# A change to a kernel

A Trainium2 kernel in Tile. Each change is traced through the code before it is run; then its result is given, and at the end why.

## The inputs

The reference program's inputs, by name, type and shape:

~~~text
L0_attn_u: float32 [8, 512, 256]
L0_attn_in_proj_w: float32 [1552, 256]
L0_attn_conv_w: float32 [1024, 1, 4]
L0_attn_conv_b: float32 [1024]
L0_attn_dt_bias: float32 [8]
L0_attn_A_log: float32 [8]
L0_attn_D: float32 [8]
L0_attn_fc_D_w: float32 [8, 512]
L0_attn_norm_w: float32 [512]
L0_attn_out_proj_w: float32 [256, 512]
L0_ffn_Wr: float32 [256, 8]
L0_ffn_br: float32 [8]
L0_ffn_W1: float32 [8, 256, 1024]
L0_ffn_b1: float32 [8, 1024]
L0_ffn_W2: float32 [8, 1024, 256]
L0_ffn_b2: float32 [8, 256]
L1_attn_Wq: float32 [256, 256]
L1_attn_Wk: float32 [256, 256]
L1_attn_Wv: float32 [256, 256]
L1_attn_Wo: float32 [256, 256]
L1_attn_W_down_kv: float32 [256, 64]
L1_attn_W_up_k: float32 [64, 256]
L1_attn_W_up_v: float32 [64, 256]
L1_ffn_router_w: float32 [8, 256]
L1_ffn_router_b: float32 [8]
L1_ffn_experts_inter: float32 [7, 256, 1024]
L1_ffn_experts_out: float32 [7, 1024, 256]
~~~

## The kernel

This version passes the check below. Parts that the changes do not touch are left out, as marked.

~~~python
from contextlib import ExitStack
import concourse.bass as bass
import concourse.tile as tile
from concourse import mybir
from concourse._compat import with_exitstack
from concourse.masks import make_identity
FP = mybir.dt.float32
I32 = mybir.dt.int32
AF = mybir.ActivationFunctionType
ALU = mybir.AluOpType
AX = mybir.AxisListType
PSUM = bass.MemoryType.PSUM
DRAM = bass.MemoryType.DRAM
P = 128
B, S, DM = 8, 512, 256
NT = B * S
NTILE = NT // P
TPB = S // P
KC = DM // P
EPS = 1e-5
DI, NH, HD, DS = 512, 8, 64, 128
HC = DI // P
NXBC = 8
NE, FF = 8, 1024
FC = FF // P
NBLK = (NT + NE * (P - 1)) // P
CAP = NT // NE
NE1 = NE - 1
NSLOT1 = NE1 * CAP
HALF = CAP // 2
# ... lines 31 to 36 left out
def bc(ap, axis, shape):
    return ap.unsqueeze(axis).to_broadcast(shape)
@with_exitstack
def tile_kernel(ctx: ExitStack, tc: tile.TileContext, t, out: bass.AP):
    nc = tc.nc
    V, A, G, T, Y = nc.vector, nc.scalar, nc.gpsimd, nc.tensor, nc.sync
    const = ctx.enter_context(tc.tile_pool(name="const", bufs=1))
    dram = ctx.enter_context(tc.tile_pool(name="dram", bufs=1, space=DRAM))
    def ctile(name, shape, dtype=FP, pool=None):
        return (pool or const).tile(shape, dtype, name=name, tag=name)
    def load(name, shape, pool=None):
        w = ctile("w_" + name, shape, pool=pool)
        Y.dma_start(out=w, in_=t[name])
        return w
# ... lines 51 to 69 left out
    G.iota(iota_b, pattern=[[1, NBLK]], base=0, channel_multiplier=0, allow_small_or_imprecise_dtypes=True)
    zero = ctile("zero", [P, DM])
    G.memset(zero, 0.0)
    xd0 = dram.tile([NBLK * P, DM], FP, name="xd0", tag="xd0")
    yd0 = dram.tile([NBLK * P, DM], FP, name="yd0", tag="yd0")
    xd1 = dram.tile([NSLOT1, DM], FP, name="xd1", tag="xd1")
    yd1 = dram.tile([NSLOT1 + 1, DM], FP, name="yd1", tag="yd1")
    x1 = dram.tile([NT, DM], FP, name="x1", tag="x1")
    xtd = dram.tile([B, P, KC, S], FP, name="xtd", tag="xtd")
    exd = dram.tile([B, 2, NH, S], FP, name="exd", tag="exd")
# ... lines 80 to 92 stand in the diff
            for c in range(TPB):
                st = pool.tile([P, 6], FP, name="st", tag="st", bufs=4)
                V.bn_stats(st, x[:, c, :])
                V.bn_aggr(mv[:, c, :], st)
            ve = pool.tile([P, TPB], FP, name="ve", tag="ve")
            V.tensor_scalar(ve, mv[:, :, 1], EPS, None, ALU.add)
            rs = rsqrt(pool, ve, [P, TPB])
            for c in range(TPB):
                V.tensor_scalar(
                    xn[:, b * TPB + c, :], x[:, c, :], mv[:, c, 0:1], rs[:, c : c + 1], ALU.subtract, ALU.mult
# ... lines 103 to 113 stand in the diff
                        pp[:, c, :], xT[:, k, c * P : (c + 1) * P], w_proj[:, k, :],
                        start=(k == 0), stop=(k == KC - 1),
                    )
            V.tensor_copy(proj[:, b * TPB : (b + 1) * TPB, :], pp)
    def rsqrt(pool, v, shape):
        sq = pool.tile(shape, FP, name="rq_s", tag="rq_s")
        A.activation(sq, v, AF.Sqrt)
        r = pool.tile(shape, FP, name="rq_r", tag="rq_r")
        V.reciprocal(r, sq)
        h = pool.tile(shape, FP, name="rq_h", tag="rq_h")
# ... lines 124 to 129 left out
    def softmax_experts(pool, logits, bias):
# ... lines 131 to 137 left out
        V.reciprocal(m, m)
        V.tensor_tensor(pr, pr, bc(m, 2, E3), ALU.mult)
        return pr
    def first_max(pool, pr, tag):
        m = pool.tile([P, NTILE], FP, name="fm_m" + tag, tag="fm_m" + tag)
        V.tensor_reduce(m, pr, AX.X, ALU.max)
        oh = pool.tile(E3, FP, name="fm_o" + tag, tag="fm_o" + tag)
        V.tensor_tensor(oh, pr, bc(m, 2, E3), ALU.is_equal)
        V.tensor_tensor(oh, oh, bc(iota_e, 1, E3), ALU.mult)
        i = pool.tile([P, NTILE], FP, name="fm_i" + tag, tag="fm_i" + tag)
# ... lines 148 to 158 stand in the diff
        cum = total
        sh = 1
        while sh < NTILE:
            nxt = pool.tile(E3, FP, name="rk_c", tag="rk_c", bufs=2)
            V.tensor_copy(nxt[:, 0:sh, :], cum[:, 0:sh, :])
            V.tensor_tensor(nxt[:, sh:, :], cum[:, sh:, :], cum[:, : NTILE - sh, :], ALU.add)
            cum = nxt
            sh *= 2
        rank = pool.tile(E3, FP, name="rk_r", tag="rk_r")
        V.tensor_tensor(rank, cum, total, ALU.subtract)
        V.tensor_tensor(rank, rank, pre.rearrange("p (t e) -> p t e", e=NE), ALU.add)
        n = pool.tile([P, NE], FP, name="rk_n", tag="rk_n")
        V.tensor_copy(n, cum[:, NTILE - 1, :])
        return rank, n
    def slots_of(pool, oh, where, tag):
        pick = pool.tile(E3, FP, name="so_p", tag="so_p")
        V.tensor_tensor(pick, oh, where, ALU.mult)
        s = pool.tile([P, NTILE], FP, name="so_s" + tag, tag="so_s" + tag)
        V.tensor_reduce(s, pick, AX.X, ALU.add)
# ... lines 178 to 203 stand in the diff
    slot0 = l0c.tile([P, NTILE], I32, name="slot0", tag="slot0")
# ... lines 205 to 236 stand in the diff
        V.tensor_reduce(nb, over, AX.X, ALU.add)
        end = big.tile([P, NE], FP, name="end", tag="end")
        V.tensor_copy(end, nb)
        for e in range(1, NE):
            V.tensor_tensor(end[:, e : e + 1], end[:, e : e + 1], end[:, e - 1 : e], ALU.add)
        first = big.tile([P, NE], FP, name="first", tag="first")
        V.tensor_tensor(first, end, nb, ALU.subtract)
        V.tensor_scalar(first, first, float(P), None, ALU.mult)
        V.tensor_tensor(rank, rank, bc(first, 1, E3), ALU.add)
        V.tensor_copy(slot0, slots_of(big, oh, rank, "a"))
        B3 = [P, NBLK, NE - 1]
        past = big.tile(B3, FP, name="past", tag="past")
        V.tensor_tensor(past, bc(end[:, : NE - 1], 1, B3), bc(iota_b, 2, B3), ALU.is_le)
        be = big.tile([P, NBLK], FP, name="be", tag="be")
        V.tensor_reduce(be, past, AX.X, ALU.add)
        V.tensor_scalar(be, be, float(P), pidx, ALU.mult, ALU.add)
        V.tensor_copy(w_idx, be)
        for i in range(NTILE):
            G.indirect_dma_start(
# ... lines 256 to 319 stand in the diff
                w = e2.tile([P, n], FP, name=name, tag=name, bufs=bufs)
                G.indirect_dma_start(
                    out=w, out_offset=None, in_=t[name], bounds_check=NE * P - 1, oob_is_err=False,
                    in_offset=bass.IndirectOffsetOnAxis(ap=w_idx[:, j : j + 1], axis=0),
                )
                got.append(w)
            return got
        def blocks():
            got = fetch(0)
            for j in range(NBLK):
                xd, w1, w2, b12 = got
# ... lines 331 to 342 stand in the diff
                        f = half * FC // 2 + i
                        for k in range(KC):
                            T.matmul(
                                hp[:, i, :], w1[:, k * FF + f * P : k * FF + (f + 1) * P],
                                xdT[:, k * P : (k + 1) * P], start=(k == 0), stop=(k == KC - 1),
# ... lines 348 to 354 stand in the diff
                    yield
                yp = bank("y_ps", [P, DM], "e")
                for f in range(FC):
                    T.matmul(
                        yp, hT[f // 4][:, f % 4, :], w2[:, f * DM : (f + 1) * DM], start=(f == 0), stop=(f == FC - 1)
# ... lines 360 to 362 left out
                yo = e2.tile([P, DM], FP, name="yo", tag="yo")
                V.tensor_tensor(yo, yp, b12[:, FC:], ALU.add)
                Y.dma_start(out=yd0[j * P : (j + 1) * P, :], in_=yo)
                yield
# ... lines 367 to 375 stand in the diff
                    bounds_check=NBLK * P - 1, oob_is_err=False,
                )
                held.append((i, xi, yg))
                yield
                if i:
                    add(*held.pop(0))
            add(*held.pop(0))
        def add(i, xi, yg):
            V.scalar_tensor_tensor(xi, yg, gate[:, i : i + 1], xi, ALU.mult, ALU.add)
            Y.dma_start(out=x1[i * P : (i + 1) * P, :], in_=xi)
        class Batch:
            def __init__(self, b):
                self.b = b
            def load(self):
                self.xT = p2.tile([P, KC, S], FP, name="xT", tag="xT")
                Y.dma_start(out=self.xT, in_=xtd[self.b])
            def project(self, o):
                pj = bank("pj", [P, S])
                for k in range(KC):
                    T.matmul(
                        pj, w_in[:, k, o * P : (o + 1) * P], self.xT[:, k, :], start=(k == 0), stop=(k == KC - 1)
                    )
                return pj
            def conv(self, q, out_):
# ... lines 400 to 420 stand in the diff
                    T.matmul(fp, fcd[:, k, :], self.x[:, k, :], start=(k == 0), stop=(k == HC - 1))
# ... lines 422 to 433 stand in the diff
                    V.scalar_tensor_tensor(y[:, to], x[:, of], d_rep[:, k : k + 1], y[:, to], ALU.mult, ALU.add)
            def tokens(self, c):
                if c == 0:
                    self.xdt, self.b_tok = {}, {}
                i, cols = self.b * TPB + c, slice(c * P, (c + 1) * P)
                xp = bank("xp", [P, DI])
                for k in range(HC):
                    T.transpose(xp[:, k * P : (k + 1) * P], self.x[:, k, cols], ident)
                for d in range(2):
                    xdt = self.xdt[c, d] = p2.tile([P, DI], FP, name="xdt", tag="xdt", bufs=8)
                    V.tensor_tensor(heads(xdt), heads(xp), bc(dt[:, i, d * NH : (d + 1) * NH], 2, HP), ALU.mult)
                bp = bank("bp", [P, 2, P])
                need = [d for d in range(2) if c != (TPB - 1, 0)[d]]
                for d in need:
                    T.transpose(bp[:, d, :], self.bc[:, 2 * d, cols], ident)
                bt = self.b_tok[c] = p2.tile([P, 2, P], FP, name="b_tok", tag="b_tok", bufs=5)
                A.copy(bt[:, need[0] : need[-1] + 1, :], bp[:, need[0] : need[-1] + 1, :])
            def z_part(self, o):
                if o == 0:
                    self.z = p1.tile([P, HC, S], FP, name="z", tag="z")
# ... lines 454 to 462 stand in the diff
                    V.scalar_tensor_tensor(y, y, 0.5, self.z[:, k, :], ALU.mult, ALU.mult)
                    A.activation(self.z[:, k, :], y, AF.Square)
            def squares(self):
                ps = bank("ss", [P, S])
                for k in range(HC):
                    T.matmul(ps[32 * k : 32 * k + 32, :], ones[:, :32], self.z[:, k, :], start=True, stop=True)
                self.ss = row("ssr")
                A.copy(self.ss, ps)
            def scale(self):
                ps = bank("sm", [P, TPB])
# ... lines 473 to 477 left out
            def output(self, c):
# ... lines 479 to 487 left out
        class Chunk:
# ... lines 489 to 494 left out
            def prepare(self):
                d = self.d
                self.au = p1.tile(H3, FP, name="au", tag="au")
                G.tensor_tensor(
                    self.au, bc(da[:, self.i, d * NH : (d + 1) * NH], 2, H3), bc(MSK[d], 1, H3), ALU.mult
                )
                if not self.first:
                    self.ex = p2.tile([P, HC, P], FP, name="ex", tag="ex", bufs=3)
                    for i in range(2):
                        Y.dma_start(
                            out=self.ex[HD * i : HD * (i + 1), :, :],
                            in_=bc(exd[self.b, d, i::2, self.cols], 0, [HD, HC, P]),
                        )
            def segments(self):
                seg = psum.tile(H3, FP, name="seg", tag="seg", bufs=1)
                for g in range(2):
                    T.matmul(
                        seg[:, g * 4 : (g + 1) * 4, :].rearrange("p h l -> p (h l)"), LOW[self.d],
                        self.au[:, g * 4 : (g + 1) * 4, :].rearrange("p h l -> p (h l)"), start=True, stop=True,
                    )
                self.mt = p2.tile(H3, FP, name="mt", tag="mt")
                A.activation(self.mt, seg, AF.Exp)
            def pairs(self, batch):
                self.bt = batch
                self.cT = batch.bc[:, 1 + 2 * self.d, self.cols]
                cb = bank("cb", [P, P], "s")
                T.matmul(cb, batch.bc[:, 2 * self.d, self.cols], self.cT, start=True, stop=True)
                self.cbm = p2.tile([P, P], FP, name="cbm", tag="cbm")
                V.tensor_tensor(self.cbm, cb, MSK[self.d], ALU.mult)
                self.xdt = batch.xdt[self.c, self.d]
                if not self.last:
                    self.xdd = p2.tile([P, DI], FP, name="xdd", tag="xdd")
                    G.tensor_tensor(
                        heads(self.xdd), heads(self.xdt), bc(dec_tok[:, self.d, self.i, :], 2, HP), ALU.mult
                    )
            def weigh(self):
                V.tensor_tensor(self.mt, self.mt, bc(self.cbm, 1, H3), ALU.mult)
            def inside(self):
# ... lines 533 to 540 left out
                lo = 1 if self.c * P + sh < 0 else 0
                hi = P - 1 if (self.c + 1) * P + sh > S else P
# ... lines 543 to 554 left out
            def behind(self):
                if self.last:
                    return
                sp = bank("sp", [P, DI], "s")
                T.matmul(sp, self.bt.b_tok[self.c][:, self.d, :], self.xdd, start=True, stop=True)
                st = state[self.d]
                if self.first:
                    A.copy(st, sp)
                else:
                    d = self.d
                    G.tensor_tensor(
                        heads(st), heads(st), bc(dec_all[:, self.i, d * NH : (d + 1) * NH], 2, HP), ALU.mult
# ... lines 567 to 576 stand in the diff
                work = []
                def put(of, name, *args):
                    if of:
                        work.append(lambda: getattr(of, name)(*args))
                if j == 0:
                    put(now, "tokens", 1), put(now, "tokens", 2), put(past, "gate")
# ... lines 583 to 589 stand in the diff
                    put(now, "z_part", 1), put(next_, "bc_part", 1), put(now, "z_part", 2)
                elif j == 6:
                    put(next_, "bc_part", 2), put(now, "z_part", 3), put(next_, "bc_part", 3)
                else:
                    if b + 2 < B:
# ... lines 595 to 618 stand in the diff
                    if next(rows, "end") == "end":
                        if batch_done < B - 1:
                            for _ in range(1):
                                if gathered[0] < TPB * batch_done:
                                    next(late, None)
                                    gathered[0] += 1
            gathered = [0]
            for n in range(N):
# ... lines 627 to 645 stand in the diff
                if ahead:
# ... lines 647 to 664 stand in the diff
            last.scale()
            for c in range(TPB):
                last.output(c)
            for _ in rows:
                pass
            for _ in late:
                pass
    l0.close()
    res = ctx.enter_context(tc.tile_pool(name="res", bufs=1))
# ... lines 674 to 676 left out
        Y.dma_start(out=x_sb[:, b * TPB : (b + 1) * TPB, :], in_=rows_of(x1, b))
    l1c = ctx.enter_context(tc.tile_pool(name="l1c", bufs=1))
    w_r = load("w_r", [P, KC, NE], l1c)
# ... lines 680 to 686 left out
    Y.dma_start(out=hv[:DL, :, :AD], in_=t["w_uv"])
# ... lines 688 to 691 left out
    A.activation(band, band, AF.Abs)
    A.activation(band, band, AF.Exp, scale=-DECAY)
    slot1 = [l1c.tile([P, NTILE], I32, name=f"slot1{k}", tag=f"slot1{k}") for k in range(2)]
    wsel = [l1c.tile([P, NTILE], FP, name=f"wsel{k}", tag=f"wsel{k}") for k in range(2)]
    xn = xs.enter_context(tc.tile_pool(name="x1", bufs=1, side="right")).tile(
        [P, NTILE, DM], FP, name="xn1", tag="xn1"
    )
    with tc.tile_pool(name="r1", bufs=2) as pool, tc.tile_pool(name="r1b", bufs=1) as big, tc.tile_pool(
# ... lines 700 to 708 stand in the diff
        rest = big.tile(E3, FP, name="rest", tag="rest")
        V.tensor_scalar(rest, oh1, -2.0, None, ALU.mult)
        V.tensor_tensor(rest, rest, pr, ALU.add)
        m2, oh2 = first_max(big, rest, "b")
        mask = big.tile(E3, FP, name="mask", tag="mask")
        for m, oh in ((m1, oh1), (m2, oh2)):
            pos = big.tile([P, NTILE], FP, name="pos", tag="pos")
# ... lines 716 to 722 stand in the diff
        V.tensor_scalar(valid, rank, float(CAP), None, ALU.is_lt)
        G.memset(valid[:, :, NE1 : NE1 + 1], 0.0)
        base = big.tile([P, NE], FP, name="base", tag="base")
        V.tensor_scalar(base, iota_e, float(CAP), float(NE * CAP - NSLOT1), ALU.mult, ALU.add)
        V.tensor_tensor(rank, rank, bc(base, 1, E3), ALU.add)
        for k, (m, oh) in enumerate(((m1, oh1), (m2, oh2))):
            V.tensor_tensor(oh, oh, valid, ALU.mult)
            sl = slots_of(big, oh, rank, "k")
            V.tensor_scalar(sl, sl, float(NSLOT1), None, ALU.add)
            V.tensor_copy(slot1[k], sl)
            V.tensor_copy(wsel[k], slots_of(big, oh, pr, "w"))
        for i in range(NTILE):
            xi = x_sb[:, i, :]
# ... lines 736 to 741 left out
    with tc.tile_pool(name="a1", bufs=1) as p1, tc.tile_pool(name="a2", bufs=2) as p2, tc.tile_pool(
        name="ap", bufs=1, space=PSUM
    ) as psum, ExitStack() as es:
        def bank(name, shape):
            return psum.tile(shape, FP, name=name, tag="bank", bufs=1)
        w_kv = p1.tile([P, KC, DL], FP, name="w_kv", tag="w_kv")
        w_kt = p2.tile([P, KC, DM], FP, name="w_kt", tag="qT", bufs=6)
        Y.dma_start(out=w_kt, in_=t["w_kt"])
        w_vt = p2.tile([P, KC, DM], FP, name="w_vt", tag="kT", bufs=6)
        Y.dma_start(out=w_vt, in_=t["w_vt"])
        w_dn = p1.tile([P, KC, DL], FP, name="w_dn", tag="w_dn")
        Y.dma_start(out=w_dn, in_=t["w_dn"])
# ... lines 754 to 759 left out
        def expert_rows(e, half):
            at = slice(e * CAP + half * HALF, e * CAP + (half + 1) * HALF)
            xd = e2.tile([P, 2, DM], FP, name="e_xd", tag="e_rows")
# ... lines 763 to 768 left out
        def experts():
            w1, xd = expert_w1(0), expert_rows(0, 0)
            for e in range(NE1):
                w2 = e1.tile([P, FC, DM], FP, name="e_w2", tag="e_w2")
                Y.dma_start(out=w2, in_=t["eo"][e])
                for half in range(2):
                    at = slice(e * CAP + half * HALF, e * CAP + (half + 1) * HALF)
                    xdT = e1.tile([P, KC, HALF], FP, name="e_xdT", tag="e_xdT")
                    tp = bank("e_tp", [P, KC, HALF])
# ... lines 778 to 782 left out
                    hT = e1.tile([P, FC, HALF], FP, name="e_hT", tag="e_hT")
# ... lines 784 to 791 left out
                    if half == 0:
                        xd = expert_rows(e, 1)
                    elif e + 1 < NE1:
                        w1, xd = expert_w1(e + 1), expert_rows(e + 1, 0)
# ... lines 796 to 807 left out
        def project(b, got):
# ... lines 809 to 816 left out
            for n in ("q", "k"):
# ... lines 818 to 831 left out
                rows = dram.tile([DM, S], FP, name=n + "d", tag=n + "d", bufs=2)
# ... lines 833 to 846 left out
        def finish(b, oT):
            for c in range(TPB):
# ... lines 849 to 853 left out
                xi = x_sb[:, b * TPB + c, :]
# ... lines 855 to 862 left out
        def combine():
            held = []
            for i in range(NTILE):
                held.append((i, [e2.tile([P, DM], FP, name="yg1", tag="row1", bufs=4) for _ in range(2)]))
# ... lines 867 to 876 left out
        def add(i, yg):
            xi = x_sb[:, i, :]
# ... lines 879 to 885 left out
        class Step:
# ... lines 887 to 896 left out
                self.p = [p2.tile([P, S], FP, name="s1", tag="s1", bufs=12) for _ in range(4)]
# ... lines 898 to 912 left out
            def transpose(self, pT, heads):
                cc = self.c % 2
                for i in heads:
                    pp = psum.tile([P, TPB, P], FP, name="p_ps", tag="p_ps", bufs=2)
# ... lines 917 to 919 left out
            def values(self, pT, op):
                half = self.c // 2
# ... lines 922 to 929 left out
        def divide(b, g, op, od, rd, held):
# ... lines 931 to 937 left out
            if j == 0:
                held.append(p1.tile([P, KC, S], FP, name="oT", tag="oT"))
# ... lines 940 to 956 left out
            if g == 3:
                urgent.insert(0, finish(b, oT))
        got = []
        for _ in project(0, got):
            pass
        xs.close()
        e1 = es.enter_context(tc.tile_pool(name="f1", bufs=1, side="right"))
# ... lines 964 to 970 stand in the diff
                while queue := half_done or urgent or idle:
                    try:
                        if next(queue[0]):
                            half_done[:] = queue[:1]
                        else:
                            half_done.clear()
                        return True
                    except StopIteration:
                        queue.pop(0)
                return False
            steps = [(b, g, c) for b in range(B) for g in range(4) for c in range(TPB)]
            N = len(steps)
# ... lines 983 to 985 left out
            for n in range(N + 3):
                if n < N:
                    b, g, c = steps[n]
                    if (g, c) == (2, 0) and b + 1 < B:
                        inputs[b + 1] = []
                        urgent.append(project(b + 1, inputs[b + 1]))
# ... lines 992 to 996 left out
                    now.scratch = scratch
                    done.append(now)
                    now.scores()
# ... lines 1000 to 1005 stand in the diff
                if 1 <= n <= N:
                    done[n - 1].exps((0, 1))
                m = n - 2
                if m >= 0 and m % 2 == 0 and m >= 2:
                    s = done[m - 1]
                    if s.c == 1:
                        s_op = psum.tile([P, S], FP, name="o_ps", tag="o_ps", bufs=1)
# ... lines 1013 to 1016 left out
                if 0 <= m < N:
                    if m % 2 == 0:
                        s_pT = [p2.tile([P, TPB, 2 * P], FP, name="pT", tag="pT", bufs=5) for _ in range(4)]
                    done[m].transpose(s_pT, (0, 1))
                if begun:
                    fill()
                if 1 <= n <= N:
                    done[n - 1].exps((2,))
                if 0 <= m < N:
                    done[m].transpose(s_pT, (2, 3))
# ... lines 1027 to 1036 stand in the diff
                        chains.remove(chain)
            for _ in rows:
                pass
def layout(i):
    import numpy as np
    def rows(w):
        return w.reshape(-1, P, w.shape[-1]).transpose(1, 0, 2)
# ... lines 1044 to 1047 left out
    w_in = i["L0_attn_in_proj_w"].T
    n_in = w_in.shape[1] - 2 * NH
    a = {
# ... lines 1051 to 1060 left out
        "dt_bias": every(np.tile(i["L0_attn_dt_bias"], 2)),
        "a_log": every(np.tile(i["L0_attn_A_log"], 2)),
# ... lines 1063 to 1099 left out
~~~

## The check

Each version is built for the chip and then run in the instruction-level simulator with its race detector on. The run must end, and the outputs must be finite and agree with the reference within bounds. A version can fail by a data race, a semaphore race, a deadlock, NaN or inf, wrong values, a read of memory that it has not written, or a refusal by the build. The simulator fills memory that was never written with NaN and refuses most reads of bytes that still belong to an earlier tile. Tile gives a tile its slot at its first write; tiles of one tag take their slots in the order in which the code first writes them, while other ready work may be reordered; a deadlock over slots is found when the kernel is built.

## Change 1, to the kernel above

~~~diff
--- before.py
+++ after.py
@@ -80,13 +80,12 @@
     fdd = dram.tile([B, NH, S], FP, name="fdd", tag="fdd")
     def rows_of(src, b):
         return src[b * S : (b + 1) * S, :].rearrange("(c p) d -> p c d", p=P)
-    def clear(dst, rows):
+    def clear(dst, rows, lo, hi):
         n = rows // P
-        A.dma_start(out=dst.rearrange("(p r) d -> p r d", p=P), in_=bc(zero, 1, [P, n, DM]))
-    clear(xd0, NBLK * P)
-    clear(xd1, NSLOT1)
-    A.dma_start(out=yd1[NSLOT1 : NSLOT1 + 1, :], in_=zero[0:1, :])
-    def norm_and_project(x_of, xn, xT_of, w_proj, n_proj, proj, pool, psum):
+        A.dma_start(
+            out=dst[: n * P, :].rearrange("(p r) d -> p r d", p=P)[:, lo:hi, :], in_=bc(zero, 1, [P, hi - lo, DM])
+        )
+    def norm_and_project(x_of, xn, xT_of, w_proj, n_proj, proj, pool, bank):
         for b in range(B):
             x = x_of(b)
             mv = pool.tile([P, TPB, 2], FP, name="mv", tag="mv")
@@ -103,11 +102,11 @@
                 )
             xT = xT_of(b)
             for k in range(KC):
-                tp = psum.tile([P, S], FP, name="tp", tag="tp", bufs=3)
+                tp = bank("tp", [P, S], 0)
                 for c in range(TPB):
                     T.transpose(tp[:, c * P : (c + 1) * P], xn[:, b * TPB + c, k * P : (k + 1) * P], ident)
                 A.copy(xT[:, k, :], tp)
-            pp = psum.tile([P, TPB, n_proj], FP, name="pp", tag="pp", bufs=2)
+            pp = bank("pp", [P, TPB, n_proj], 1)
             for c in range(TPB):
                 for k in range(KC):
                     T.matmul(
@@ -148,11 +147,11 @@
         V.tensor_reduce(i, oh, AX.X, ALU.min)
         V.tensor_tensor(oh, bc(i, 2, E3), bc(iota_e, 1, E3), ALU.is_equal)
         return m, oh
-    def ranks(pool, psum, mask):
+    def ranks(pool, bank, mask):
         flat = mask.rearrange("p t e -> p (t e)")
-        pre = psum.tile([P, NTILE * NE], FP, name="pre", tag="pp", bufs=2)
+        pre = bank("pre", [P, NTILE * NE], 1)
         T.matmul(pre, row_lt, flat, start=True, stop=True)
-        tot = psum.tile([P, NTILE * NE], FP, name="tot", tag="pp", bufs=2)
+        tot = bank("tot", [P, NTILE * NE], 1)
         T.matmul(tot, ones, flat, start=True, stop=True)
         total = pool.tile(E3, FP, name="rk_t", tag="rk_t")
         V.tensor_copy(total, tot.rearrange("p (t e) -> p t e", e=NE))
@@ -178,26 +177,41 @@
         return s
     l0 = ctx.enter_context(ExitStack())
     l0c = l0.enter_context(tc.tile_pool(name="l0c", bufs=1))
-    w_in = load("w_in", [P, KC, 2 * P * HC + NXBC * P - DI], l0c)
+    m1 = l0.enter_context(tc.tile_pool(name="m1", bufs=1))
+    m2 = l0.enter_context(tc.tile_pool(name="m2", bufs=2))
+    mp = l0.enter_context(tc.tile_pool(name="mp", bufs=1, space=PSUM))
+    xs = ctx.enter_context(ExitStack())
+    xn = xs.enter_context(tc.tile_pool(name="x0", bufs=1, side="right")).tile(
+        [P, NTILE, DM], FP, name="xn0", tag="xn0"
+    )
+    r0 = ExitStack()
+    r0p = r0.enter_context(tc.tile_pool(name="r0", bufs=2))
+    r0b = r0.enter_context(tc.tile_pool(name="r0b", bufs=1))
+    us = {}
+    def ask(b):
+        us[b] = m1.tile([P, TPB, DM], FP, name="u", tag="u", bufs=2)
+        Y.dma_start(out=us[b], in_=rows_of(t["u"], b))
+    ask(0)
     w_small = load("w_small", [P, KC, 2 * NH + NE], l0c)
-    w_out = load("w_out", [P, HC, DM], l0c)
-    norm_w = load("norm_w", [P, HC], l0c)
+    ask(1)
+    dt_bias = load("dt_bias", [P, 2 * NH], l0c)
+    a_log = load("a_log", [P, 2 * NH], l0c)
+    br = load("br", [P, NE], l0c)
     conv_w = load("conv_w", [P, NXBC, 4], l0c)
     conv_b = load("conv_b", [P, NXBC], l0c)
     d_rep = load("d_rep", [P, HC], l0c)
     d_col = load("d_col", [NH, 1], l0c)
     fcd = load("fcd", [P, HC, NH], l0c)
-    dt_bias = load("dt_bias", [P, 2 * NH], l0c)
-    a_log = load("a_log", [P, 2 * NH], l0c)
-    br = load("br", [P, NE], l0c)
-    for k in range(HC):
-        V.tensor_scalar(w_out[:, k, :], w_out[:, k, :], norm_w[:, k : k + 1], None, ALU.mult)
+    norm_w = load("norm_w", [P, HC], l0c)
+    w_in = ctile("w_in", [P, KC, 2 * P * HC + NXBC * P - DI], pool=l0c)
+    w_out = ctile("w_out", [P, HC, DM], pool=l0c)
     V.tensor_scalar(conv_w, conv_w, 0.5, None, ALU.mult)
     V.tensor_scalar(conv_b, conv_b, 0.5, None, ALU.mult)
     share = ctile("share", [P, 1], pool=l0c)
     G.memset(share, 1.0 / (32 * DI))
     LOW, MSK = (row_gt, row_lt), (row_le, row_ge)
     D3 = [P, NTILE, 2 * NH]
+    f2 = "p t e -> p (t e)"
     dt = l0c.tile(D3, FP, name="dt", tag="dt")
     da = l0c.tile(D3, FP, name="da", tag="da")
     gate = l0c.tile([P, NTILE], FP, name="gate", tag="gate")
@@ -205,32 +219,57 @@
     w_idx = l0c.tile([P, NBLK], I32, name="w_idx", tag="w_idx")
     dec_tok = l0c.tile([P, 2, NTILE, NH], FP, name="dec_tok", tag="dec_tok")
     dec_all = l0c.tile(D3, FP, name="dec_all", tag="dec_all")
-    xs = ctx.enter_context(ExitStack())
-    xn = xs.enter_context(tc.tile_pool(name="x0", bufs=1, side="right")).tile(
-        [P, NTILE, DM], FP, name="xn0", tag="xn0"
-    )
-    with tc.tile_pool(name="r0", bufs=2) as pool, tc.tile_pool(name="r0b", bufs=1) as big, tc.tile_pool(
-        name="r0p", bufs=2, space=PSUM
-    ) as psum:
+    def bank(name, shape, tag="gen"):
+        return mp.tile(shape, FP, name=name, tag=("e", "s")[tag] if isinstance(tag, int) else tag, bufs=2)
+    def row(name):
+        return m2.tile([P, S], FP, name=name, tag="row", bufs=8)
+    def route():
+        pool, big = r0p, r0b
         proj = big.tile([P, NTILE, 2 * NH + NE], FP, name="proj0", tag="proj0")
+        xTs = {}
         def keep(b):
             Y.dma_start(out=xtd[b], in_=xTs[b])
         def x_of(b):
             if b:
                 keep(b - 1)
-            x = pool.tile([P, TPB, DM], FP, name="u", tag="u", bufs=3)
-            Y.dma_start(out=x, in_=rows_of(t["u"], b))
-            return x
-        xTs = {}
+            if b >= 2:
+                ask(b)
+            n = NBLK // B + 1
+            clear(xd0, NBLK * P, b * n, min(NBLK, (b + 1) * n))
+            if b == 3:
+                Y.dma_start(out=w_in, in_=t["w_in"])
+            if b == 5:
+                Y.dma_start(out=w_out, in_=t["w_out"])
+            return us[b]
         def xT_of(b):
-            xTs[b] = pool.tile([P, KC, S], FP, name="xT", tag="xT", bufs=3)
+            xTs[b] = m2.tile([P, KC, S], FP, name="xT", tag="xT")
             return xTs[b]
-        norm_and_project(x_of, xn, xT_of, w_small, 2 * NH + NE, proj, pool, psum)
+        norm_and_project(x_of, xn, xT_of, w_small, 2 * NH + NE, proj, pool, bank)
         keep(B - 1)
+        v, u, z, z2 = (row(n).rearrange("p (t e) -> p t e", e=2 * NH) for n in ("sp_v", "sp_u", "sp_z", "sp_z2"))
+        V.tensor_tensor(v, proj[:, :, : 2 * NH], bc(dt_bias, 1, D3), ALU.add)
+        A.activation(u, v, AF.Abs)
+        A.activation(u, u, AF.Exp, scale=-1.0)
+        V.tensor_scalar(z, u, 2.0, None, ALU.add)
+        V.reciprocal(z, z)
+        V.tensor_tensor(z, z, u, ALU.mult)
+        V.tensor_tensor(z2, z, z, ALU.mult)
+        acc = u
+        V.tensor_scalar(acc, z2, 1.0 / 17.0, 1.0 / 15.0, ALU.mult, ALU.add)
+        for k in range(13, 0, -2):
+            V.tensor_tensor(acc, acc, z2, ALU.mult)
+            V.tensor_scalar(acc, acc, 1.0 / k, None, ALU.add)
+        V.tensor_tensor(acc, acc, z, ALU.mult)
+        V.tensor_scalar(acc, acc, 2.0, None, ALU.mult)
+        V.scalar_tensor_tensor(dt.rearrange(f2), v.rearrange(f2), 0.0, acc.rearrange(f2), ALU.max, ALU.add)
+        ea = big.tile([P, 2 * NH], FP, name="ea", tag="ea")
+        A.activation(ea, a_log, AF.Exp)
+        V.tensor_scalar(ea, ea, -1.0, None, ALU.mult)
+        V.tensor_tensor(da, dt, bc(ea, 1, D3), ALU.mult)
         pr = softmax_experts(big, proj[:, :, 2 * NH :], br)
         m, oh = first_max(big, pr, "a")
         V.tensor_copy(gate, m)
-        rank, n = ranks(big, psum, oh)
+        rank, n = ranks(big, bank, oh)
         over = big.tile([P, NE, NTILE], FP, name="over", tag="over")
         V.tensor_tensor(over, bc(n, 2, [P, NE, NTILE]), bc(iota_t, 1, [P, NE, NTILE]), ALU.is_gt)
         nb = big.tile([P, NE], FP, name="nb", tag="nb")
@@ -256,64 +295,39 @@
                 out=xd0, out_offset=bass.IndirectOffsetOnAxis(ap=slot0[:, i : i + 1], axis=0),
                 in_=xn[:, i, :], in_offset=None, bounds_check=NBLK * P - 1, oob_is_err=False,
             )
-        v = big.tile(D3, FP, name="sp_v", tag="sp_v")
-        V.tensor_tensor(v, proj[:, :, : 2 * NH], bc(dt_bias, 1, D3), ALU.add)
-        u = big.tile(D3, FP, name="sp_u", tag="sp_u")
-        A.activation(u, v, AF.Abs)
-        A.activation(u, u, AF.Exp, scale=-1.0)
-        z = big.tile(D3, FP, name="sp_z", tag="sp_z")
-        V.tensor_scalar(z, u, 2.0, None, ALU.add)
-        V.reciprocal(z, z)
-        V.tensor_tensor(z, z, u, ALU.mult)
-        z2 = big.tile(D3, FP, name="sp_z2", tag="sp_z2")
-        V.tensor_tensor(z2, z, z, ALU.mult)
-        acc = u
-        V.tensor_scalar(acc, z2, 1.0 / 17.0, 1.0 / 15.0, ALU.mult, ALU.add)
-        f2 = "p t e -> p (t e)"
-        for k in range(13, 0, -2):
-            V.tensor_tensor(acc, acc, z2, ALU.mult)
-            V.tensor_scalar(acc, acc, 1.0 / k, None, ALU.add)
-        V.tensor_tensor(acc, acc, z, ALU.mult)
-        V.tensor_scalar(acc, acc, 2.0, None, ALU.mult)
-        V.scalar_tensor_tensor(dt.rearrange(f2), v.rearrange(f2), 0.0, acc.rearrange(f2), ALU.max, ALU.add)
-        ea = big.tile([P, 2 * NH], FP, name="ea", tag="ea")
-        A.activation(ea, a_log, AF.Exp)
-        V.tensor_scalar(ea, ea, -1.0, None, ALU.mult)
-        V.tensor_tensor(da, dt, bc(ea, 1, D3), ALU.mult)
-        dp = psum.tile([P, 2, NTILE * NH], FP, name="dp", tag="tp", bufs=3)
+    def decays():
+        dp = bank("dp", [P, 2, NTILE * NH], 0)
         for d in range(2):
             T.matmul(
                 dp[:, d, :].rearrange("p (t h) -> p t h", h=NH), LOW[d], da[:, :, d * NH : (d + 1) * NH],
                 start=True, stop=True,
             )
         A.activation(dec_tok.rearrange("p d t h -> p d (t h)"), dp, AF.Exp)
-        ta = psum.tile([P, NTILE * 2 * NH], FP, name="ta", tag="tp", bufs=3)
+        ta = bank("ta", [P, NTILE * 2 * NH], 0)
         T.matmul(ta, ones, da.rearrange(f2), start=True, stop=True)
         A.activation(dec_all.rearrange(f2), ta, AF.Exp)
         for b in range(B):
             for d in range(2):
-                ct = psum.tile([NH, S], FP, name="ct", tag="tp", bufs=3)
+                ct = bank("ct", [NH, S], 0)
                 for c in range(TPB):
                     T.matmul(
                         ct[:, c * P : (c + 1) * P], da[:, b * TPB + c, d * NH : (d + 1) * NH], MSK[d],
                         start=True, stop=True,
                     )
-                e8 = pool.tile([NH, S], FP, name="e8", tag="e8", bufs=3)
-                A.activation(e8, ct, AF.Exp)
-                Y.dma_start(out=exd[b, d], in_=e8)
-    with tc.tile_pool(name="m1", bufs=1) as p1, tc.tile_pool(name="m2", bufs=2) as p2, tc.tile_pool(
-        name="mp", bufs=1, space=PSUM
-    ) as psum, ExitStack() as es:
+                e8 = row("e8")
+                A.activation(e8[:NH, :], ct, AF.Exp)
+                Y.dma_start(out=exd[b, d], in_=e8[:NH, :])
+    route()
+    for k in range(HC):
+        V.tensor_scalar(w_out[:, k, :], w_out[:, k, :], norm_w[:, k : k + 1], None, ALU.mult)
+    with ExitStack() as es:
+        p1, p2, psum = m1, m2, mp
         H3 = [P, NH, P]
         HP = [P, NH, HD]
-        def bank(name, shape, tag="gen"):
-            return psum.tile(shape, FP, name=name, tag=tag, bufs=2)
         def heads(ap):
             return ap.rearrange("p (h e) -> p h e", e=HD)
-        def row(name):
-            return p2.tile([P, S], FP, name=name, tag="row", bufs=6)
         def fetch(j):
-            xd = e2.tile([P, DM], FP, name="xd", tag="xd")
+            xd = e2.tile([P, DM], FP, name="xd", tag="xd", bufs=3)
             Y.dma_start(out=xd, in_=xd0[j * P : (j + 1) * P, :])
             got = [xd]
             for name, n, bufs in (("w1", KC * FF, 2), ("w2", FC * DM, 2), ("b12", FC + DM, 2)):
@@ -331,12 +345,12 @@
                 tp = bank("xdT_ps", [P, DM], "e")
                 for k in range(KC):
                     T.transpose(tp[:, k * P : (k + 1) * P], xd[:, k * P : (k + 1) * P], ident)
-                xdT = e2.tile([P, DM], FP, name="xdT", tag="xdT")
+                xdT = e2.tile([P, DM], FP, name="xdT", tag="xdT", bufs=3)
                 A.copy(xdT, tp)
                 if j + 1 < NBLK:
                     got = fetch(j + 1)
                 yield
-                hT = [e2.tile([P, FC // 2, P], FP, name="hT", tag="hT", bufs=3) for _ in range(2)]
+                hT = [e2.tile([P, FC // 2, P], FP, name="hT", tag="hT", bufs=2) for _ in range(2)]
                 for half in range(2):
                     hp = bank("h_ps", [P, FC // 2, P], "e")
                     for i in range(FC // 2):
@@ -348,7 +362,7 @@
                             )
                     for i in range(FC // 2):
                         f = half * FC // 2 + i
-                        if i % 2:
+                        if half == 0:
                             A.activation(hT[half][:, i, :], hp[:, i, :], AF.Relu, bias=b12[:, f : f + 1])
                         else:
                             V.tensor_scalar(hT[half][:, i, :], hp[:, i, :], b12[:, f : f + 1], 0.0, ALU.add, ALU.max)
@@ -367,9 +381,9 @@
         def gather():
             held = []
             for i in range(NTILE):
-                xi = e2.tile([P, DM], FP, name="xi", tag="xi", bufs=3)
+                xi = e2.tile([P, DM], FP, name="xi", tag="xd", bufs=3)
                 Y.dma_start(out=xi, in_=x1[i * P : (i + 1) * P, :])
-                yg = e2.tile([P, DM], FP, name="yg", tag="yg", bufs=3)
+                yg = e2.tile([P, DM], FP, name="yg", tag="xdT", bufs=3)
                 G.indirect_dma_start(
                     out=yg, out_offset=None, in_=yd0,
                     in_offset=bass.IndirectOffsetOnAxis(ap=slot0[:, i : i + 1], axis=0),
@@ -400,21 +414,23 @@
                 pj = self.project(HC + q)
                 cv = row("cv")
                 A.activation(cv, pj, AF.Identity, bias=conv_b[:, q : q + 1], scale=conv_w[:, q, 3:4])
-                for s in range(1, 4):
-                    V.scalar_tensor_tensor(
-                        cv[:, s:], pj[:, : S - s], conv_w[:, q, 3 - s : 4 - s], cv[:, s:], ALU.mult, ALU.add
-                    )
-                th = row("th")
-                A.activation(th, cv, AF.Tanh)
-                V.scalar_tensor_tensor(out_, th, 1.0, cv, ALU.add, ALU.mult)
+                def taps():
+                    for s in range(1, 4):
+                        V.scalar_tensor_tensor(
+                            cv[:, s:], pj[:, : S - s], conv_w[:, q, 3 - s : 4 - s], cv[:, s:], ALU.mult, ALU.add
+                        )
+                    th = row("th")
+                    A.activation(th, cv, AF.Tanh)
+                    return lambda: V.scalar_tensor_tensor(out_, th, 1.0, cv, ALU.add, ALU.mult)
+                return taps
             def x_part(self, q):
                 if q == 0:
                     self.x = p1.tile([P, HC, S], FP, name="x", tag="x")
-                self.conv(q, self.x[:, q, :])
+                return self.conv(q, self.x[:, q, :])
             def bc_part(self, q):
                 if q == 0:
                     self.bc = p2.tile([P, NXBC - HC, S], FP, name="bc", tag="bc")
-                self.conv(HC + q, self.bc[:, q, :])
+                return self.conv(HC + q, self.bc[:, q, :])
             def skip(self):
                 fp = bank("fp", [NH, S])
                 for k in range(HC):
@@ -422,12 +438,18 @@
                 fd = row("fd")
                 A.activation(fd[:NH, :], fp, AF.Identity, bias=d_col)
                 Y.dma_start(out=fdd[self.b], in_=fd[:NH, :])
+            def ask(self, k):
+                if k == 0:
+                    self.fr = {}
+                self.fr[k] = p2.tile([P, S], FP, name="fr", tag="fr")
+                for i in range(2):
+                    Y.dma_start(
+                        out=self.fr[k][HD * i : HD * (i + 1), :], in_=bc(fdd[self.b, 2 * k + i, :], 0, [HD, S])
+                    )
             def start(self, k):
                 if k == 0:
                     self.yT = p2.tile([P, HC, S], FP, name="yT", tag="yT")
-                fr = row("fr")
-                for i in range(2):
-                    Y.dma_start(out=fr[HD * i : HD * (i + 1), :], in_=bc(fdd[self.b, 2 * k + i, :], 0, [HD, S]))
+                fr = self.fr[k]
                 y, x = self.yT[:, k, :], self.x[:, k, :]
                 V.tensor_tensor(y, x, fr, ALU.mult)
                 for to, of in ((slice(1, S), slice(0, S - 1)), (slice(0, S - 1), slice(1, S))):
@@ -454,9 +476,9 @@
                 pj = self.project(o)
                 th = row("tz")
                 A.activation(th, pj, AF.Tanh, scale=0.5)
-                V.scalar_tensor_tensor(self.z[:, o, :], th, 1.0, pj, ALU.add, ALU.mult)
+                return lambda: V.scalar_tensor_tensor(self.z[:, o, :], th, 1.0, pj, ALU.add, ALU.mult)
             def gate(self):
-                self.u = p1.tile([P, TPB, DM], FP, name="u", tag="u")
+                self.u = p1.tile([P, TPB, DM], FP, name="u", tag="u", bufs=2)
                 Y.dma_start(out=self.u, in_=rows_of(t["u"], self.b))
                 for k in range(HC):
                     y = self.yT[:, k, :]
@@ -567,10 +589,41 @@
                     )
                     V.tensor_tensor(st, st, sp, ALU.add)
         state = [p1.tile([P, DI], FP, name=f"st{d}", tag=f"st{d}") for d in range(2)]
+        batch = {b: Batch(b) for b in range(B)}
+        chunk = [Chunk(n) for n in range(2 * TPB * B)]
+        N = len(chunk)
+        pending = []
+        def slot(work=None):
+            new = work() if work else None
+            pending[:] = [more for more in [p() for p in pending] if callable(more)]
+            if callable(new):
+                pending.append(new)
+        first = batch[0]
+        first.load()
+        for q in range(4):
+            slot(lambda: first.x_part(q))
+        slot(), slot()
+        first.skip()
+        first.ask(0), first.ask(1)
+        for q in range(4):
+            slot(lambda: first.bc_part(q))
+            if q < 2:
+                first.start(q)
+                first.ask(q + 2)
+        slot(), slot()
+        first.start(2), first.start(3)
+        first.tokens(0), first.tokens(3)
+        chunk[0].prepare()
+        chunk[0].segments()
+        chunk[1].prepare()
+        chunk[0].pairs(first)
+        chunk[0].weigh()
+        decays()
+        batch[1].load()
+        r0.close()
+        xs.close()
+        e2 = es.enter_context(tc.tile_pool(name="e2", bufs=2, side="right"))
         with tc.manual_schedule(engines=ENGINES):
-            batch = {b: Batch(b) for b in range(B)}
-            chunk = [Chunk(n) for n in range(2 * TPB * B)]
-            N = len(chunk)
             def others(n):
                 b, j = n // 8, n % 8
                 now, past, next_ = batch[b], batch.get(b - 1), batch.get(b + 1)
@@ -583,7 +636,7 @@
                 elif j == 1:
                     put(past, "squares"), put(next_, "x_part", 0), put(past, "scale"), put(next_, "x_part", 1)
                 elif j in (2, 3):
-                    put(past, "output", 2 * j - 4), put(next_, "x_part", j), put(past, "output", 2 * j - 3)
+                    put(next_, "x_part", j), put(past, "output", 2 * j - 4), put(past, "output", 2 * j - 3)
                 elif j == 4:
                     put(next_, "skip"), put(now, "z_part", 0), put(next_, "bc_part", 0)
                 elif j == 5:
@@ -595,24 +648,6 @@
                         batch[b + 2].load()
                     put(next_, "tokens", 0), put(next_, "tokens", 3)
                 return work
-            batch[0].load()
-            batch[1].load()
-            for q in range(4):
-                batch[0].x_part(q)
-            batch[0].skip()
-            for q in range(4):
-                batch[0].bc_part(q)
-            chunk[0].prepare()
-            for k in range(HC):
-                batch[0].start(k)
-            batch[0].tokens(0)
-            batch[0].tokens(3)
-            chunk[0].segments()
-            chunk[1].prepare()
-            chunk[0].pairs(batch[0])
-            chunk[0].weigh()
-            xs.close()
-            e2 = es.enter_context(tc.tile_pool(name="e2", bufs=2, side="right"))
             rows, late = blocks(), gather()
             def fill(n):
                 for _ in range(n):
@@ -627,19 +662,20 @@
                 batch_done = n // 8 - (n % 8 < 4)
                 work = others(n)
                 now = chunk[n]
+                next_ = batch.get(n // 8 + 1)
                 ahead = chunk[n + 1] if n + 1 < N else None
-                begun = n >= 3
+                begun = n >= 2
+                def turn():
+                    slot(work.pop(0) if work else None)
                 if ahead:
                     ahead.segments()
                 if n + 2 < N:
                     chunk[n + 2].prepare()
-                if work:
-                    work.pop(0)()
+                turn()
                 if begun:
                     fill(1)
                 now.inside()
-                if work:
-                    work.pop(0)()
+                turn()
                 if begun:
                     fill(1)
                 now.before()
@@ -647,18 +683,23 @@
                     ahead.pairs(batch[ahead.b])
                 if begun:
                     fill(1)
-                if work:
-                    work.pop(0)()
+                turn()
                 now.behind()
                 if ahead:
                     ahead.weigh()
                 if begun:
                     fill(1)
-                for w in work:
-                    w()
-                if n % 8 >= 5 and n // 8 + 1 < B:
-                    for k in ((0,), (1,), (2, 3))[n % 8 - 5]:
-                        batch[n // 8 + 1].start(k)
+                while work:
+                    turn()
+                if n // 8 + 1 < B:
+                    what = {4: "a0 a1", 5: "s0 a2", 6: "s1 a3 s2", 7: "s3"}.get(n % 8, "")
+                    for w in what.split():
+                        (next_.ask if w[0] == "a" else next_.start)(int(w[1]))
+                if n % 8 == 3 and n // 8 < NE1:
+                    e = n // 8
+                    clear(xd1, NSLOT1, TPB * e, TPB * (e + 1))
+                    if e == 0:
+                        A.dma_start(out=yd1[NSLOT1 : NSLOT1 + 1, :], in_=zero[0:1, :])
             last = batch[B - 1]
             last.gate()
             last.squares()
@@ -700,9 +741,11 @@
         name="r1p", bufs=2, space=PSUM
     ) as psum:
         proj = big.tile([P, NTILE, NE], FP, name="proj1", tag="proj1")
+        def bank(name, shape, tag):
+            return psum.tile(shape, FP, name=name, tag=("tp", "pp")[tag], bufs=3 - tag)
         norm_and_project(
             lambda b: x_sb[:, b * TPB : (b + 1) * TPB, :], xn, lambda b: xnT[:, :, b * S : (b + 1) * S],
-            w_r, NE, proj, pool, psum,
+            w_r, NE, proj, pool, bank,
         )
         pr = softmax_experts(big, proj, rb)
         m1, oh1 = first_max(big, pr, "a")
@@ -716,7 +759,7 @@
             V.tensor_scalar(pos, m, 0.0, None, ALU.is_gt)
             V.tensor_tensor(oh, oh, bc(pos, 2, E3), ALU.mult)
         V.tensor_tensor(mask, oh1, oh2, ALU.add)
-        rank, _ = ranks(big, psum, mask)
+        rank, _ = ranks(big, bank, mask)
         noop = big.tile([P, NTILE], FP, name="noop", tag="noop")
         V.tensor_tensor(noop, pr[:, :, NE1], mask[:, :, NE1], ALU.mult)
         valid = big.tile(E3, FP, name="valid", tag="valid")
@@ -964,7 +1007,7 @@
         e2 = es.enter_context(tc.tile_pool(name="f2", bufs=2, side="right"))
         with tc.manual_schedule(engines=ENGINES):
             finished, combined = set(), set()
-            urgent, idle, chains = [], [experts()], []
+            urgent, idle, chains = [], [], []
             rows = combine()
             half_done = []
             def fill():
@@ -1000,6 +1043,8 @@
                 for chain in list(chains):
                     if next(chain, "end") == "end":
                         chains.remove(chain)
+                if n == 20:
+                    idle.append(experts())
                 begun = n >= 6
                 if begun:
                     fill()
@@ -1027,10 +1072,9 @@
                 if 1 <= n <= N:
                     done[n - 1].exps((3,))
                 if begun:
-                    if not fill():
-                        next(rows, None)
-                    if n % 2 and not fill():
-                        next(rows, None)
+                    for _ in range(2):
+                        if not fill() and n > 20:
+                            next(rows, None)
             while fill() or chains:
                 for chain in list(chains):
                     if next(chain, "end") == "end":
~~~

### Trace

1. Hunks in order.
 - `clear` takes a row range `lo:hi`; the three up-front clears of `xd0`, `xd1` and the last row of `yd1` go.
 - `norm_and_project` and `ranks` take a `bank` function: in layer 0, PSUM tags "e" and "s" of pool `mp`.
 - `m1`, `m2`, `mp` open early; `x0` is on the right; `r0`, `r0b` are in an ExitStack; `u` goes to `m1` with 2 buffers.
 - `w_in`, `w_out` become bare tiles, loaded in `x_of` at b = 3 and 5.
 - The softplus moves ahead of the routing, into `row` tiles (tag "row", now 8).
 - The code that writes `dec_tok`, `dec_all` and `exd` becomes a function `decays()`.
 - e2 tags: `xd` 3, `xdT` 3, `hT` 2; `xi` and `yg` share `xd` and `xdT`.
 - `conv` and `z_part` return deferred closures run by `slot`; `fr` gets its own tag and `ask`.
 - The startup sequence moves before `decays()` and out of `manual_schedule`; the loop uses `turn`.
 - Layer 1: a `bank` wrapper, and experts queued at n == 20.

2. Do the ranged clears cover everything? NBLK = (4096 + 8·127)//128 = 39, so n = 39//8 + 1 = 5. The trips give 0:5, 5:10, …, 30:35, and at b = 7 `min(39, 40)`, so 35:39. All of `xd0` is cleared, before the scatters emitted later in `route`. For `xd1`, NSLOT1 = 3584 and n = 28; e = 0..6 gives 0:4 … 24:28. The `yd1` row is cleared at e = 0. Covered.

3. Do the PSUM shapes fit? Tags "gen", "e" and "s" at 2 banks each plus `seg` (8·128·4 = 4096 bytes, 2 banks) make 8. `tp` is 2048 bytes, `pp` 4·24·4 = 384, `dp` 2·256·4 = 2048, `ta` 2048, `pre` 1024. Each fits one bank. Layer 1 gives "tp" 3 and "pp" 2, as before.

4. SBUF, since buffers grow. Visible bytes per partition in the main loop, with about 4,400 guessed for `const`:
 - l0c about 25,670.
 - m1: u 8192, x 8192, z 8192, states 4096, au 4096 = 32,768.
 - m2: xT 8192, bc 16384, yT 16384, row 16384, fr 4096, xdt 16384, b_tok 5120, ex 6144, mt 8192, cbm 1024, xdd 4096 = 102,400.
 - e2: xd 3072, w1 16384, w2 16384, b12 2112, xdT 3072, hT 4096, yo 2048 = 47,168.
 
 The sum is about 212,400. The Trainium skill's SBUF page gives about 208 KiB usable, 212,992. The tiles in left-out lines (`scale`, `const`) decide the remaining few hundred bytes, so no refusal can be shown. In the route phase, `xn0` (32,768) replaces e2 and leaves about 15,000 for r0 and r0b, whose visible tiles come to about 13,600.

5. Is `u` recycled safely? `ask(0)` and `ask(1)` fill both slots; `ask(2)` in `x_of(2)` follows every read of us[0]. For `xT` with 2 buffers, `keep(b - 1)` is emitted in `x_of(b)`, before the write of xT(b + 1) that needs that slot. `w_in` is loaded at b = 3 and first read in `first.x_part(0)`; `w_out` is loaded at b = 5 and scaled after `route()`. All writes precede their reads.

6. Can the deferred closures deadlock over "gen" (2 banks)? A `slot` call runs the new work first, with at most one pending `pj` still live. `tokens` uses `xp` and then `bp`: `xp` is last read by the two `V.tensor_tensor` before `bp` is first written, so one free bank suffices. The pending taps then free the older `pj`. In `row`, cv(q), th(q) and their neighbours number about four, under 8. No cycle shows.

7. Do the deferred writes land before their readers?
 - For x_part(3) at j = 3: turn 1 projects, turn 2 runs the taps, turn 3 the final write; `skip` comes at j = 4.
 - With `past` None (b = 0), `turn` still calls `slot` three times, so the drain is the same.
 - For bc_part(3), the last work at j = 6: taps run in turn 1 of j = 7, the final write in turn 2.
 - `ahead.pairs` for the next batch comes after that turn 2. `tokens(3)` reads bc part 2, final at j = 6.
 
 In startup, `slot(), slot()` drains before `skip` and before `tokens`. These close.

8. What does the startup read, now that it precedes `decays()`? The printed order is:
 `first.tokens(0), first.tokens(3)`, `chunk[0].prepare()`, `chunk[0].segments()`, `chunk[1].prepare()`, `chunk[0].pairs(first)`, `chunk[0].weigh()`, `decays()`.
 - `tokens` reads `dt`, written in `route`.
 - `prepare` reads `da`, also written in `route`; its `exd` read is under `if not self.first`.
 - `segments` reads `LOW` and `au`.
 - `pairs` reads `bc`, `MSK` and `xdt`, and then: `if not self.last:` … `G.tensor_tensor(heads(self.xdd), heads(self.xdt), bc(dec_tok[:, self.d, self.i, :], 2, HP), ALU.mult)`.

9. Who writes `dec_tok` before that read? The only printed writer is `A.activation(dec_tok.rearrange("p d t h -> p d (t h)"), dp, AF.Exp)`, which this change put inside `decays()`. Formerly it ran in the r0 block, ahead of every `pairs`. Now `decays()` is called two lines after `chunk[0].pairs(first)`. `route()` does not touch `dec_tok`, and neither do the loads.

10. Does `self.last` spare chunk 0? Its definition is left out. But `behind` returns when `last`, and only a `first`, non-last chunk runs `A.copy(st, sp)`, which initialises the state. `tokens` makes `b_tok` for direction d unless `c == (TPB - 1, 0)[d]`, so the last chunk is c = 3 forward and c = 0 backward. With 4 chunks per direction, the chunk opening a sequence is not its last. Startup calls `tokens(0)` and `tokens(3)`, the opening chunks of the two directions. So chunk 0 takes the branch and reads 8 values of `dec_tok` per partition.

11. Could scheduling repair the order? Dependencies follow traced order: the GpSimd read comes first, so the later ACT write becomes a write-after-read and is held behind it. Nothing lets the read see the later Exp. At the read, `dec_tok` has had no first write and so owns no slot. The access is to memory never written, on every schedule.

12. Remaining places. `dec_all` is first read in `behind`, and `exd` in `prepare` of chunk 2 onward, both in the loop after `decays()`. `xi`/`yg` take the tags `xd`/`xdT` only after `rows` is exhausted. With `hT` at 2, the `yp` matmuls release both halves before the next block writes. In layer 1, `rows` advances only with n > 20, after `experts()` is queued. No second fault shows.

13. Weighing: the tight SBUF total is open, and the slot order closes. The `dec_tok` read ahead of its only writer is certain and early. The forecast is a read of unwritten memory. NaN through `xdd` into the state would be the other face of the same fault, if the read itself were let through.

Verdict before the run: it reads memory that it has not written, or goes out of bounds (chance of passing: 4 in 100).

### Result

The version read memory that it had not written, or went out of bounds.

~~~text
RuntimeError: Attempt to read data for sbuf tensor dec_tok_150 (id: 38) accessed memory that's uninitialized
~~~

## Trying a fix

Step 9 found this fault. The message's `dec_tok_150` (id: 38) is the `dec_tok` tile that `chunk[0].pairs(first)` reads before `decays()` writes it. A repair must put that write first; moving one call does so and keeps `decays()` out of `route()`.

~~~diff
--- before.py
+++ after.py
@@ -617,7 +617,7 @@
         chunk[0].segments()
         chunk[1].prepare()
+        decays()
         chunk[0].pairs(first)
         chunk[0].weigh()
-        decays()
         batch[1].load()
         r0.close()
~~~

The Exp into `dec_tok` now precedes its first read, and `decays()` needs only `da`, constants, "e" banks and `row` tiles, none of which `pairs` or `weigh` supplies. `dec_all` and `exd` are still written before the loop reads them. No tile or buffer is added, so the space total is unchanged. The remaining risk is a fault in the reordered main loop that the early stop hid, or in a left-out line; a pass is likely. Chance of passing: 88 in 100.

The patched version passed the check.

The run confirms that calling `decays()` ahead of `chunk[0].pairs(first)` passes the check; the patched version was not run on a chip. It cures the fault and keeps the softplus, the early startup and the separate `decays()`. It gives up a little of the startup order: the `ct`/`exd` loop, which chunk 0 does not need, now also stands ahead of `pairs` and `weigh` in the code.

## Why change 1 failed

The deciding rule is the check's refusal of a read of memory that the version has not written. Dependencies follow traced order, so an Exp traced after the read cannot supply it.

In the earlier passing kernel the same read in `pairs` was protected because the Exp stood in the r0 block, ahead of the whole startup.

On a chip. A chip would be harmed, by the code (not run): leftover SBUF bytes scale `xdd`, which the matmul in `behind` puts into `sp`, and `A.copy(st, sp)` makes that the running state.

The trace in hindsight. The forecast was right. Steps 8 and 9 decided it: the printed startup order, then the single printed writer inside `decays()`. Step 11's order argument holds too.

The recounted figures hold: 39 blocks, 28 rows, 32,768, 102,400 and 47,168 bytes. Step 4 rested on a guessed 4,400 for `const` and on left-out tiles; step 10 inferred `self.last` from `tokens` and `behind`, and step 12 took chunks 0 and 1 as first, though the definition of `self.first` is left out.

The failing run reached execution, so the doubts on space and on slot deadlock are settled for the build. Its message bears out that the unwritten read happens, as step 10's inference requires. The trace named no second fault, and the run of the patched version showed none.

To carry over. When a change moves precomputation later or pulls its consumers earlier, list each tile the precomputation writes and find its first read in the new traced order, following the branches inside called methods.
